# A change to a kernel

A Trainium2 kernel in Tile. Each change is traced through the code before it is run; then its result is given, and at the end why.

## The inputs

From the reference program:

~~~python
kernel_name = 'mk_perceiver_d1_seqx_r4_2cb2ee'
~~~

The reference program's inputs, by name, type and shape:

~~~text
x: float32 [16, 64, 1024]
ctx_4096: float32 [16, 1024, 1024]
L0_xattn_Wq: float32 [1024, 1024]
L0_xattn_Wk: float32 [1024, 256]
L0_xattn_Wv: float32 [1024, 256]
L0_xattn_Wo: float32 [1024, 1024]
L0_attn_wq: float32 [1024, 1024]
L0_attn_bq: float32 [1024]
L0_attn_wk: float32 [1024, 256]
L0_attn_bk: float32 [256]
L0_attn_wv: float32 [1024, 256]
L0_attn_bv: float32 [256]
L0_ffn_w_gate: float32 [2752, 1024]
L0_ffn_w_up: float32 [2752, 1024]
L0_ffn_w_down: float32 [1024, 2752]
L0_ffn_s_gate: float32 [1]
L0_ffn_s_up: float32 [1]
L0_ffn_s_down: float32 [1]
~~~

## The kernel

This version passes the check below.

~~~python
import math
from contextlib import ExitStack
import numpy as np
import concourse.bass as bass
import concourse.tile as tile
from concourse import bass_isa, mybir
from concourse.masks import make_identity
from concourse._compat import with_exitstack
F32 = mybir.dt.float32
BF = mybir.dt.bfloat16
F8 = mybir.dt.float8e4
AF = mybir.ActivationFunctionType
ALU = mybir.AluOpType
AX = mybir.AxisListType
PSUM = bass.MemoryType.PSUM
DRAM = bass.MemoryType.DRAM
P = 128
DIM = 1024
B = 16
NQ = 64
NK = 1024
NT = B * NQ // P
KC = DIM // P
HD = 32
KVD = 256
INTER = 2752
NCH = 8
CW = INTER // NCH
NIC = (INTER + P - 1) // P
LAST = INTER - (NIC - 1) * P
NW = INTER * DIM
EPS = 1e-5
SCALE = HD ** -0.5
SQRT7 = math.sqrt(7.0)
MAGIC = 12582912.0
ARENA = 201.125
@with_exitstack
def kernel_body(
    ctx: ExitStack,
    tc: tile.TileContext,
    x: bass.AP,
    ctxT: bass.AP,
    wq: bass.AP,
    wkv: bass.AP,
    wo: bass.AP,
    wq2: bass.AP,
    wkv2: bass.AP,
    bq: bass.AP,
    bk: bass.AP,
    bv: bass.AP,
    wg: bass.AP,
    wu: bass.AP,
    wd: bass.AP,
    sg: bass.AP,
    su: bass.AP,
    sd: bass.AP,
    rope: bass.AP,
    out: bass.AP,
):
    nc = tc.nc
    const = ctx.enter_context(tc.tile_pool(name="const", bufs=1))
    small = ctx.enter_context(tc.tile_pool(name="small", bufs=6))
    arenap = ctx.enter_context(tc.tile_pool(name="arena", bufs=1))
    ps_t = ctx.enter_context(tc.tile_pool(name="ps_t", bufs=1, space=PSUM))
    ps_m = ctx.enter_context(tc.tile_pool(name="ps_m", bufs=2, space=PSUM))
    ps_w_closed = ExitStack()
    ps_w = ps_w_closed.enter_context(tc.tile_pool(name="ps_w", bufs=1, space=PSUM))
    turns = [0]
    def t_tile(shape, dtype, name, n=None):
        turns[0] ^= 1
        n = turns[0] if n is None else n
        return ps_t.tile(shape, dtype, tag=f"t{n}", name=name)
    def m_tile(name):
        return ps_m.tile([P, 512], F32, tag="m", name=name)
    arena = arenap.tile([P, int(ARENA * 256)], F32, name="arena")
    def place(kb, shape, dtype=F32):
        first, n = round(kb * 256), math.prod(shape) * mybir.dt.size(dtype)
        a = arena[:, first : first + (n + 3) // 4]
        if dtype != F32:
            a = a.bitcast(dtype)
        a = a[:, : math.prod(shape)]
        if len(shape) > 1:
            names = [f"a{i}" for i in range(len(shape))]
            sizes = dict(zip(names[1:], shape[1:]))
            a = a.rearrange(f"p ({' '.join(names)}) -> p {' '.join(names)}", **sizes)
        return a
    class Ring:
        def __init__(self, *kbs):
            self.kbs, self.n = kbs, 0
        def next(self, shape, dtype=F32):
            kb = self.kbs[self.n % len(self.kbs)]
            self.n += 1
            return place(kb, shape, dtype)
    ident = const.tile([P, P], F32, name="ident")
    make_identity(nc, ident)
    ident_b = const.tile([P, P], BF, name="ident_b")
    neg_half = const.tile([P, 1], F32, name="neg_half")
    nc.gpsimd.memset(neg_half, -0.5)
    ones = const.tile([P, HD], F32, name="ones")
    nc.vector.memset(ones, 1.0)
    pick = const.tile([P, 2, HD], F32, name="pick")
    nc.vector.memset(pick, 0.0)
    for g in range(2):
        nc.vector.memset(pick[:, g, g : g + 1], 1.0)
    minus = const.tile([P, P], BF, name="minus")
    nc.vector.memset(minus, -1.0)
    bq_sb = const.tile([P, 8], F32, name="bq_sb")
    bk_sb = const.tile([P, 2], F32, name="bk_sb")
    asum = const.tile([P, 3, 2 * NCH], F32, name="asum")
    tot = const.tile([P, 3], F32, name="tot")
    wmean = const.tile([P, 3], F32, name="wmean")
    inverse = const.tile([P, 3], F32, name="inverse")
    magic = const.tile([P, 2], F32, name="magic")
    for i, c in enumerate((MAGIC, -MAGIC)):
        nc.vector.memset(magic[:, i : i + 1], c)
    wscale = const.tile([P, 3], F32, name="wscale")
    beta = const.tile([P, NT], F32, name="beta")
    cgate = const.tile([P, NT], F32, name="cgate")
    cup = const.tile([P, NT], F32, name="cup")
    dram = ctx.enter_context(tc.tile_pool(name="dram", bufs=1, space=DRAM))
    ternary = [
        [dram.tile([P, INTER], F8, name=f"ternary{m}_{c}") for c in range(NCH)] for m in range(2)
    ]
    ternary_d = dram.tile([NCH, P, INTER], F8, name="ternary2")
    ternary.append([ternary_d[c] for c in range(NCH)])
    tops = [dram.tile([1, 1024], F32, name=f"tops{i}") for i in range(2)]
    def layernorm(dst, src, name):
        made = []
        return [
            lambda: made.append(layernorm_scale(src, name)),
            lambda: nc.vector.tensor_scalar(
                dst, src, made[0][0][:, 0:1], made[0][1], ALU.subtract, ALU.mult
            ),
        ]
    def layernorm_scale(src, name):
        stats = small.tile([P, 2, 6], F32, tag="stats", name=f"st_{name}")
        for i in range(2):
            nc.vector.bn_stats(stats[:, i, :], src[:, bass.ts(i, 512)])
        mv = small.tile([P, 2], F32, tag="mv", name=f"mv_{name}")
        nc.vector.bn_aggr(mv, stats.rearrange("p a b -> p (a b)"))
        ve = small.tile([P, 1], F32, tag="ve", name=f"ve_{name}")
        nc.vector.tensor_scalar_add(ve, mv[:, 1:2], EPS)
        rstd = small.tile([P, 1], F32, tag="rstd", name=f"rs_{name}")
        nc.gpsimd.tensor_tensor(rstd, ve, neg_half, ALU.pow)
        return mv, rstd
    qa = [place(16 * g, [B * 4 * NQ]) for g in range(2)]
    queries = [a.rearrange("p (b r q) -> p b r q", r=4, q=NQ) for a in qa]
    outputs = [a.rearrange("p (t r b q) -> p t r b q", r=4, b=2, q=NQ) for a in qa]
    kv_ring = Ring(32, 40, 48, 56)
    stream = Ring(64, 80)
    x1 = [place(112 + 4 * t, [DIM]) for t in range(NT)]
    xs = [place(kb, [DIM]) for kb in (96, 100, 104, 108, 184, 188, 128, 132)]
    p_ring = Ring(*range(112, 168, 8))
    acc = place(168, [4, 256])
    shift_by = place(176, [1024])
    most = place(180, [1024])
    ws_ring, ternary_at = Ring(184, 195.75), 190.71875
    rs = place(192.25, [256])
    aside = [place(193.25 + g, [256]) for g in range(2)]
    blocks = place(176, [1024])
    turned_top = place(195.25, [HD])
    quarters = most[:, 0:P].rearrange("p (i q) -> p i q", i=4)
    def load_x(dst, t):
        nc.sync.dma_start(dst, x[bass.ts(t, P), :])
    def load(src):
        st = stream.next([KC, 512])
        nc.sync.dma_start(st, src)
        return st
    def load_queries(st, src, engine, pieces):
        n = 4 // pieces
        for i in range(pieces):
            engine.dma_start(st[:, i * n : (i + 1) * n], src[:, i * n : (i + 1) * n])
        return st
    def matmul_steps(out, lhsT, rhs, done):
        made = []
        def piece(first):
            if first:
                made.append(out())
            for k in range(0, 4) if first else range(4, KC):
                nc.tensor.matmul(
                    made[0], lhsT=lhsT(k), rhs=rhs(k), start=(k == 0), stop=(k == KC - 1)
                )
            if not first:
                done(made[0])
        return [lambda: piece(True), lambda: piece(False)]
    wkvs = place(96, [KC, 512])
    first = stream.next([KC, 512])
    for k in range(KC):
        nc.sync.dma_start(first[:, k, :], ctxT[0, 0, :, k, :])
        nc.scalar.dma_start(wkvs[:, k, :], wkv[:, k, :])
    nc.scalar.copy(ident_b, ident)
    for t in range(NT // 2):
        load_x(x1[t], t)
    wqs = [load_queries(place(144, [4, KC, P]), wq[0], nc.sync, 2)]
    second = load(ctxT[0, 1])
    wqs.append(load_queries(place(160, [4, KC, P]), wq[1], nc.sync, 1))
    for t in range(NT // 2, NT):
        load_x(x1[t], t)
    for i, s in enumerate((sg, su, sd)):
        nc.sync.dma_start(wscale[:, i : i + 1], s.to_broadcast([P, 1]))
    nc.sync.dma_start(bq_sb, bq)
    nc.sync.dma_start(bk_sb, bk)
    def transposed(dst, xn, name, tile, engines):
        for i in range(2):
            tp = tile(f"{name}_{i}")
            tp = tp.rearrange("p (k q) -> p k q", k=4)
            for k in range(4):
                nc.tensor.transpose(tp[:, k, :], xn[:, bass.ts(i * 4 + k, P)], ident)
            if engines[i] == "act":
                nc.scalar.copy(dst[i], tp)
            else:
                nc.vector.tensor_copy(dst[i], tp)
    def tt_tile(name):
        return t_tile([P, 512], F32, name)
    n1T = [[place(kb + 8 * i, [4, 512]) for i in range(2)] for kb in (48, 64)]
    n1s = x1
    def transpose1(t):
        cols = bass.ts(t % 4, P)
        dst = [a[:, :, cols] for a in n1T[t // 4]]
        transposed(dst, n1s[t], f"n1p_{t}", tt_tile, ("act", "act"))
    def query(half, g, r, xT):
        dst = queries[g][:, half * 8 : half * 8 + 8, r, :]
        return matmul_steps(
            lambda: m_tile(f"q_{half}_{g}_{r}"),
            lambda k: wqs[g][:, r, k, :],
            lambda k: xT[k // 4][:, k % 4, :],
            lambda ps: nc.scalar.mul(dst, ps.rearrange("p (b q) -> p b q", q=NQ), SCALE),
        )
    ctx_halves = {(0, 0): first, (0, 1): second}
    def load_context(b, h):
        ctx_halves[b, h] = load(ctxT[b, h])
    def project(b):
        kT = kv_ring.next([2, NK])
        v = kv_ring.next([8, KVD])
        key_steps, value_steps = [], []
        def keys(h, g):
            return matmul_steps(
                lambda: m_tile(f"k_{b}_{h}_{g}"),
                lambda k: wkvs[:, k, bass.ts(g, P)],
                lambda k: ctx_halves[b, h][:, k, :],
                lambda ps: nc.scalar.copy(kT[:, g, bass.ts(h, 512)], ps),
            )
        def values(h, kt):
            ps = m_tile(f"v_{b}_{h}_{kt}")
            for k in range(KC):
                nc.tensor.matmul(
                    ps[:, :KVD],
                    lhsT=ctx_halves[b, h][:, k, bass.ts(kt, P)],
                    rhs=wkvs[:, k, KVD:],
                    start=(k == 0),
                    stop=(k == KC - 1),
                )
            nc.scalar.copy(v[:, h * 4 + kt, :], ps[:, :KVD])
        for h in range(2):
            key_steps.append(keys(h, 0) + keys(h, 1))
            value_steps.append([lambda h=h, kt=kt: values(h, kt) for kt in range(4)])
        return kT, v, key_steps, value_steps
    def project_first(kT, v):
        keys = [m_tile(f"k_first_{g}") for g in range(2)]
        vs = [ps_w.tile([P, 2, 2, 256], F32, tag=f"w{h}", name=f"v_first_{h}") for h in range(2)]
        for k in range(KC):
            for g in range(2):
                nc.tensor.matmul(
                    keys[g],
                    lhsT=wkvs[:, k, bass.ts(g, P)],
                    rhs=first[:, k, :],
                    start=(k == 0),
                    stop=(k == KC - 1),
                )
            for kt in range(4):
                nc.tensor.matmul(
                    vs[kt // 2][:, kt % 2, 0, :],
                    lhsT=first[:, k, bass.ts(kt, P)],
                    rhs=wkvs[:, k, KVD:],
                    start=(k == 0),
                    stop=(k == KC - 1),
                )
        for g in range(2):
            nc.scalar.copy(kT[:, g, 0:512], keys[g])
        for h in range(2):
            nc.scalar.copy(v[:, 2 * h : 2 * h + 2, :], vs[h][:, :, 0, :])
    wd_flat = wd.rearrange("i h -> (i h)").rearrange("(c p f) -> c p f", c=NCH, p=P)
    HALF = INTER // 2
    pieces_of_w = [(m, c) for m in range(3) for c in range(2 * NCH)]
    loaded = []
    def half_of(a, c):
        return a[:, (c % 2) * HALF : (c % 2 + 1) * HALF]
    def weight_source(m, c):
        whole = wd_flat[c // 2] if m == 2 else (wg, wu)[m][c // 2].rearrange("p k o -> p (k o)")
        return half_of(whole, c)
    def load_piece(i):
        if i < 2 * len(pieces_of_w):
            m, c = pieces_of_w[i % len(pieces_of_w)]
            st = ws_ring.next([HALF])
            nc.sync.dma_start(st, weight_source(m, c))
            loaded.append((i, m, c, st))
    def treat_piece():
        if not loaded:
            return
        i, m, c, st = loaded.pop(0)
        if i < len(pieces_of_w):
            nc.scalar.activation(st, st, AF.Abs, accum_out=asum[:, m, c : c + 1])
        else:
            nc.scalar.activation(
                st, st, AF.Identity, scale=inverse[:, m : m + 1], bias=magic[:, 0:1]
            )
            q = place(ternary_at, [HALF], F8)
            nc.scalar.activation(q, st, AF.Sign, bias=magic[:, 1:2], saturate=False)
            nc.sync.dma_start(half_of(ternary[m][c // 2], c), q)
        if i + 2 not in (len(pieces_of_w), len(pieces_of_w) + 1):
            load_piece(i + 2)
    def thresholds():
        nc.vector.tensor_reduce(tot, asum, AX.X, ALU.add)
        nc.gpsimd.partition_all_reduce(wmean, tot, P, bass_isa.ReduceOp.add)
    def thresholds_end():
        nc.vector.tensor_scalar_mul(wmean, wmean, 1.0 / NW)
        nc.vector.tensor_scalar_add(inverse, wmean, EPS)
        nc.vector.reciprocal(inverse, inverse)
        nc.vector.tensor_tensor(wscale, wscale, wmean, ALU.mult)
        for i in range(2):
            load_piece(len(pieces_of_w) + i)
    def in_parts(to, m):
        rest = small.tile([P, 32], F32, tag="rest")
        rest = rest[:, : math.prod(m.shape[1:])].rearrange("p (a b) -> p a b", b=m.shape[2])
        nc.vector.tensor_copy(to[:, :, :, 0], m)
        nc.vector.tensor_tensor(rest, m, to[:, :, :, 0], ALU.subtract)
        nc.vector.tensor_copy(to[:, :, :, 1], rest)
        nc.vector.tensor_tensor(to[:, :, :, 2], rest, to[:, :, :, 1], ALU.subtract)
    class Unit:
        def __init__(self, n, kT, v):
            self.n, self.b, self.g, self.kT, self.v = n, n // 2, n % 2, kT, v
            self.pts = []
        def by_key(self, i):
            ws = [
                ps_w.tile([P, 2, 2, 256], F32, tag=f"w{h}", name=f"t_{self.n}_{i}_{h}")
                for h in range(2)
            ]
            for a in range(2):
                for jj in range(4):
                    rows = bass.ts(jj, HD)
                    nc.tensor.matmul(
                        ws[jj // 2][:, jj % 2, a, :],
                        lhsT=self.kT[rows, self.g, bass.ts(i * 2 + a, P)],
                        rhs=qa[self.g][rows, bass.ts(self.b, 256)],
                        start=True,
                        stop=True,
                    )
            pt = p_ring.next([4, 2, 256])
            self.pts.append(pt)
            for turn in range(2):
                mine, other = turn, 1 - turn
                nc.scalar.copy(pt[:, 2 * mine : 2 * mine + 2], ws[mine])
                m = most[:, bass.ts(other, 512)].rearrange("p (j c) -> p j c", j=2)
                w = ws[other]
                if i == 0:
                    nc.vector.tensor_reduce(m, w.rearrange("p j a c -> p j c a"), AX.X, ALU.max)
                else:
                    for a in range(2):
                        nc.vector.tensor_tensor(m, w[:, :, a], m, ALU.max)
        def reduce(self):
            nc.vector.transpose(blocks, most)
            top = small.tile([P, HD], F32, tag="top", name=f"top_{self.n}")
            nc.vector.tensor_reduce(
                top, blocks.rearrange("p (b k) -> p b k", k=HD), AX.X, ALU.max
            )
            for i in range(4):
                nc.vector.transpose(quarters[0:HD, i, :], top[bass.ts(i, HD), :])
            nc.vector.tensor_reduce(
                turned_top[0:HD], quarters[0:HD].rearrange("p i q -> p q i"), AX.X, ALU.max
            )
        def spread(self):
            row = tops[self.n % 2]
            nc.scalar.dma_start(row.rearrange("o (n c) -> (o n) c", n=HD), turned_top[0:HD])
        def everywhere(self):
            nc.scalar.dma_start(shift_by, tops[self.n % 2].to_broadcast([P, 1024]))
        def exponentials(self, i):
            pt = self.pts[i]
            by = shift_by.rearrange("p (j c) -> p j c", j=4)[:, :, None, :]
            nc.vector.tensor_tensor(pt, pt, by.to_broadcast([P, 4, 2, 256]), ALU.subtract)
            nc.scalar.activation(pt, pt, AF.Exp)
            if i == 0:
                nc.gpsimd.tensor_tensor(acc, pt[:, :, 0], pt[:, :, 1], ALU.add)
            else:
                for a in range(2):
                    nc.gpsimd.tensor_tensor(acc, acc, pt[:, :, a], ALU.add)
        def values(self, waves):
            if waves[0] == 0:
                self.po = t_tile([P, 512], F32, f"o_{self.n}", 0)
            for i in waves:
                for a in range(2):
                    kt = i * 2 + a
                    for jj in range(4):
                        nc.tensor.matmul(
                            self.po[bass.ts(jj, HD), 0:256],
                            lhsT=self.v[:, kt, bass.ts(self.g * 4 + jj, HD)],
                            rhs=self.pts[i][:, jj, a, :],
                            start=(kt == 0),
                            stop=(kt == 7),
                        )
        def finish(self):
            for jj in range(4):
                nc.tensor.matmul(
                    self.po[bass.ts(jj, HD), 256:512],
                    lhsT=ones,
                    rhs=acc[:, jj, :],
                    start=True,
                    stop=True,
                )
            nc.vector.reciprocal(rs, self.po[:, 256:512])
            view = outputs[self.g][:, self.b // 2]
            split = lambda a: a.rearrange("p (r q) -> p r q", q=NQ)
            if self.b % 2 == 0:
                nc.vector.tensor_tensor(aside[self.g], self.po[:, 0:256], rs, ALU.mult)
            else:
                nc.vector.tensor_tensor(
                    view[:, :, 1, :], split(self.po[:, 0:256]), split(rs), ALU.mult
                )
                nc.gpsimd.tensor_copy(view[:, :, 0, :], split(aside[self.g]))
    wos = []
    def project_out(t, h):
        cols = bass.ts(h, 512)
        return matmul_steps(
            lambda: m_tile(f"wo_{t}_{h}"),
            lambda k: outputs[k // 4][:, t, k % 4, :, :],
            lambda k: wos[h][:, k, :],
            lambda ps: nc.vector.tensor_tensor(xs[t][:, cols], ps, xs[t][:, cols], ALU.add),
        )
    n2T = [[place(kb, [4, 512]) for kb in kbs] for kbs in ((136, 144), (48, 56))]
    n2_ring = Ring(180, 176)
    n2s = {}
    kT2 = place(112, [2, B, NQ])
    v2 = place(120, [NT, KVD])
    sh2_ring = Ring(152, 154)
    oS = place(156, [2, 4, 2, NQ])
    sS = place(160, [4, 2, NQ])
    parts2 = [place(162 + 2 * i, [8, 4, HD], BF) for i in range(2)]
    p2_ring = Ring(136, 144)
    biased_ring = Ring(172, 174)
    turned_ring = Ring(168, 170)
    rope_sb = place(192.25, [2 * NQ])
    bv_sb = place(192.75, [KVD])
    wkvs2 = place(32, [KC, 512])
    wqs2 = []
    swap = [(i + HD // 2) % HD for i in range(HD)]
    def norm2(t):
        n2s[t] = n2_ring.next([DIM])
        for step in layernorm(n2s[t], xs[t], f"n2_{t}"):
            step()
    def transpose2(t, tile):
        half, tl = t // 4, t % 4
        cols = bass.ts(tl, P)
        transposed([a[:, :, cols] for a in n2T[half]], n2s[t], f"n2p_{t}", tile, ("act", "dve"))
    def rotary(dst, ps, bias):
        split = lambda a: a.rearrange("p (b q) -> p b q", q=NQ)
        cos, sin = (
            rope_sb[:, None, i * NQ : (i + 1) * NQ].to_broadcast([P, 8, NQ]) for i in range(2)
        )
        biased, turned = biased_ring.next([512]), turned_ring.next([512])
        nc.scalar.activation(biased, ps, AF.Identity, bias=bias)
        nc.vector.stream_shuffle(turned, biased, swap)
        nc.vector.tensor_tensor(split(turned), split(turned), sin, ALU.mult)
        nc.gpsimd.tensor_tensor(split(biased), split(biased), cos, ALU.mult)
        nc.gpsimd.tensor_tensor(dst, split(biased), split(turned), ALU.add)
    def project2(half):
        bs = slice(half * 8, half * 8 + 8)
        def chunk(name, dst, w, col, bias):
            return matmul_steps(
                lambda: m_tile(f"{name}_{half}"),
                lambda k: w(k, col),
                lambda k: n2T[half][k // 4][:, k % 4, :],
                lambda ps: rotary(dst, ps, bias),
            )
        def values(tl):
            ps = m_tile(f"v2_{half}_{tl}")
            for k in range(KC):
                nc.tensor.matmul(
                    ps[:, :KVD],
                    lhsT=n2T[half][k // 4][:, k % 4, bass.ts(tl, P)],
                    rhs=wkvs2[:, k, KVD:],
                    start=(k == 0),
                    stop=(k == KC - 1),
                )
            nc.vector.tensor_tensor(v2[:, half * 4 + tl, :], ps[:, :KVD], bv_sb, ALU.add)
        steps = []
        kv_weight = lambda k, g: wkvs2[:, k, bass.ts(g, P)]
        for g in range(2):
            steps += chunk(f"k2_{g}", kT2[:, g, bs, :], kv_weight, g, bk_sb[:, g : g + 1])
        steps += [lambda tl=tl: values(tl) for tl in range(4)]
        for g in range(2):
            for r in range(4):
                n = g * 4 + r
                steps += chunk(
                    f"q2_{n}",
                    queries[g][:, bs, r, :],
                    lambda k, r, g=g: wqs2[g][:, r, k, :],
                    r,
                    bq_sb[:, n : n + 1],
                )
        return steps
    class Tile2:
        def __init__(self, t, w):
            self.t, self.w = t, w
        def by_query(self):
            t = self.t
            s = self.w.rearrange("p j (c k) -> p j c k", k=NQ)
            for c in range(8):
                b2, g, rp = c // 4, c // 2 % 2, c % 2
                for jj in range(4):
                    rows = bass.ts(jj, HD)
                    nc.tensor.matmul(
                        s[:, jj, c, :],
                        lhsT=qa[g][rows, bass.ds((2 * t + b2) * 256 + rp * P, P)],
                        rhs=kT2[rows, g, 2 * t + b2, :],
                        start=True,
                        stop=True,
                    )
            top = small.tile([P, 4, 8], F32, tag="top32", name=f"top2_{t}")
            nc.vector.tensor_reduce(top, s, AX.X, ALU.max)
            self.top = top
        def shift(self):
            in_parts(parts2[self.t % 2], self.top.rearrange("p j c -> p c j"))
        def turn(self):
            tp = t_tile([P, 8 * P], BF, f"shp2_{self.t}")
            for c in range(8):
                nc.tensor.transpose(
                    tp[:, bass.ts(c, P)],
                    parts2[self.t % 2][:, c].rearrange("p j k -> p (j k)"),
                    ident_b,
                )
            self.sh = sh2_ring.next([2, 2, 256], BF)
            nc.scalar.copy(self.sh.rearrange("p b g c -> p (b g c)"), tp)
        def by_key(self):
            t = self.t
            s = self.w.rearrange("p j (g c) -> p j g c", g=2)
            for b2 in range(2):
                for jj in range(4):
                    rows = bass.ts(jj, HD)
                    nc.tensor.matmul(
                        self.w[bass.ts(b2, NQ), jj, :],
                        lhsT=minus[rows, 0:NQ],
                        rhs=self.sh[rows, b2].rearrange("p g c -> p (g c)"),
                        start=True,
                        stop=False,
                    )
            for g in range(2):
                for b2 in range(2):
                    for jj in range(4):
                        rows = bass.ts(jj, HD)
                        b = 2 * t + b2
                        nc.tensor.matmul(
                            s[bass.ts(b2, NQ), jj, g, :],
                            lhsT=kT2[rows, g, b, :],
                            rhs=qa[g][rows, bass.ts(b, 256)],
                            start=False,
                            stop=(g == 1),
                        )
            self.p = p2_ring.next([4, 2, 256])
            nc.scalar.activation(
                self.p.rearrange("p j g c -> p (j g c)"),
                self.w.rearrange("p j c -> p (j c)"),
                AF.Exp,
                scale=SCALE,
            )
        def values(self):
            t, p, w = self.t, self.p, self.w
            for g in range(2):
                for jj in range(4):
                    for b2 in range(2):
                        rows = bass.ts(b2, NQ)
                        nc.tensor.matmul(
                            w[bass.ts(jj, HD), b2, bass.ts(g, 256)],
                            lhsT=v2[rows, t, bass.ts(g * 4 + jj, HD)],
                            rhs=p[rows, jj, g, :],
                            start=True,
                            stop=True,
                        )
            for g in range(2):
                for jj in range(4):
                    for b2 in range(2):
                        rows = bass.ts(b2, NQ)
                        nc.tensor.matmul(
                            w[bass.ts(jj, HD), 2 + b2, 0:256],
                            lhsT=pick[rows, g, :],
                            rhs=p[rows, jj, g, :],
                            start=(g == 0),
                            stop=(g == 1),
                        )
            for b2 in range(2):
                nc.scalar.copy(
                    oS[:, :, :, b2, :], w[:, b2].rearrange("p (g r q) -> p g r q", g=2, q=NQ)
                )
            nc.scalar.copy(
                sS.rearrange("p r b q -> p b r q"),
                w[:, 2:4, 0:256].rearrange("p b (r q) -> p b r q", q=NQ),
            )
        def finish(self):
            t, w = self.t, self.w
            flat = lambda a: a.rearrange("p b q -> p (b q)")
            for r in range(4):
                nc.tensor.transpose(w[:, 2, bass.ts(r, P)], flat(sS[:, r]), ident)
            for g in range(2):
                for r in range(4):
                    nc.tensor.transpose(w[:, g, bass.ts(r, P)], flat(oS[:, g, r]), ident)
            rt = small.tile([P, 4, 4, 2], F32, tag="rt", name=f"rt_{t}")
            nc.vector.reciprocal(
                rt, w[:, 2].rearrange("p (r j c) -> p r j c", r=4, j=4)[:, :, :, 0:2]
            )
            done = oS.rearrange("p g r b q -> p g (r b q)")
            for g in range(2):
                nc.vector.tensor_tensor(
                    done[:, g].rearrange("p (j r d) -> p r j d", j=4, r=4),
                    w[:, g].rearrange("p (r j d) -> p r j d", r=4, j=4),
                    rt[:, :, :, g : g + 1].to_broadcast([P, 4, 4, HD]),
                    ALU.mult,
                )
            nc.gpsimd.tensor_tensor(xs[t], xs[t], done.rearrange("p g c -> p (g c)"), ALU.add)
    xn3_at, xq_at = 180, 166
    xqT = [
        place(kb, [KC, P], BF)
        for kb in (176, 178, 193.75, 195.75, 168.5, 170.5, 93.9375, 28)
    ]
    inter = [
        place(kb, [INTER]) for kb in (48, 58.75, 69.5, 80.25, 0, 10.75, 136, 146.75)
    ]
    wb_ring = Ring(32, 34.6875, 37.375, 40.0625, 91.25, 42.75)
    relu_ring = Ring(45.4375, 192.25)
    prod_ring = Ring(172.5, 174)
    wds = [place(112 + c if c < 16 else 6 + c, [DIM], F8) for c in range(NIC)]
    q_ring = Ring(157.5, 162.875)
    qT_ring = Ring(48, 59)
    xq3 = {}
    wbs = {}
    def quantize(t):
        xn = place(xn3_at, [DIM])
        statistics, normalize = layernorm(xn, xs[t], f"n3_{t}")
        b = beta[:, t : t + 1]
        rb = small.tile([P, 1], F32, tag="rb", name=f"rb_{t}")
        def magnitude():
            normalize()
            nc.vector.tensor_reduce(b, xn, AX.X, ALU.add, apply_absolute_value=True)
        def rounded():
            nc.vector.tensor_scalar_mul(b, b, 1.0 / DIM)
            nc.vector.tensor_scalar_add(rb, b, EPS)
            nc.vector.reciprocal(rb, rb)
            nc.vector.tensor_scalar(xn, xn, SQRT7, rb, ALU.mult, ALU.mult)
            nc.vector.tensor_scalar(xn, xn, -8.0, 7.0, ALU.max, ALU.min)
            xq3[t] = place(xq_at, [DIM], BF)
            nc.vector.tensor_scalar(xq3[t], xn, MAGIC, MAGIC, ALU.add, ALU.subtract)
            nc.gpsimd.tensor_tensor(cgate[:, t : t + 1], b, wscale[:, 0:1], ALU.mult)
            nc.gpsimd.tensor_tensor(cup[:, t : t + 1], b, wscale[:, 1:2], ALU.mult)
        return [statistics, magnitude, rounded]
    def transpose3(t):
        tp = t_tile([P, KC, P], BF, f"xqp_{t}")
        for k in range(KC):
            nc.tensor.transpose(tp[:, k, :], xq3[t][:, bass.ts(k, P)], ident_b)
        nc.scalar.copy(xqT[t], tp)
    def fetch(n):
        wbs[n] = []
        for i in range(2):
            q = wb_ring.next([KC, CW], F8)
            nc.sync.dma_start(q.rearrange("p k o -> p (k o)"), ternary[i][n % NCH])
            wbs[n].append(q)
    def gate_up(n, t, banks):
        c = n % NCH
        relu, prod = relu_ring.next([CW]), prod_ring.next([CW])
        for i in range(2):
            ps = banks(i)
            for k in range(KC):
                nc.tensor.matmul(
                    ps[:, :CW],
                    lhsT=xqT[t][:, k, :],
                    rhs=wbs[n][i][:, k, :],
                    start=(k == 0),
                    stop=(k == KC - 1),
                )
            if i == 0:
                nc.scalar.activation(relu, ps[:, :CW], AF.Relu, scale=cgate[:, t : t + 1])
        nc.vector.scalar_tensor_tensor(
            prod, ps[:, :CW], cup[:, t : t + 1], relu, ALU.mult, ALU.mult
        )
        nc.gpsimd.tensor_tensor(inter[t][:, bass.ts(c, CW)], prod, relu, ALU.mult)
    cos_down, q8, qTs = {}, {}, {}
    def quantize8(t):
        gamma = small.tile([P, 1], F32, tag="gamma", name=f"gamma_{t}")
        rg = small.tile([P, 1], F32, tag="rg", name=f"rg_{t}")
        def magnitude():
            nc.vector.tensor_reduce(gamma, inter[t], AX.X, ALU.max, apply_absolute_value=True)
            nc.vector.tensor_scalar_add(rg, gamma, EPS)
            nc.vector.reciprocal(rg, rg)
        def scale():
            nc.vector.tensor_scalar(inter[t], inter[t], 127.0, rg, ALU.mult, ALU.mult)
        def rounded():
            q8[t] = q_ring.next([INTER], BF)
            nc.vector.tensor_scalar(q8[t], inter[t], MAGIC, MAGIC, ALU.add, ALU.subtract)
            co = small.tile([P, 1], F32, tag="co", name=f"co_{t}")
            nc.vector.tensor_scalar(co, gamma, 1.0 / 127.0, wscale[:, 2:3], ALU.mult, ALU.mult)
            cos_down[t] = co
        return [magnitude, scale, rounded]
    def fetch_down():
        wd_rows = ternary_d.rearrange("c p f -> (c p f)").rearrange("(i h) -> i h", h=DIM)
        nc.gpsimd.memset(wds[NIC - 1][LAST:], 0.0)
        for c0, c1 in ((0, 16), (16, NIC - 1)):
            nc.sync.dma_start(
                place(112 if c0 == 0 else 22, [c1 - c0, DIM], F8),
                wd_rows[c0 * P : c1 * P].rearrange("(c p) h -> p c h", p=P),
            )
        nc.sync.dma_start(wds[NIC - 1][:LAST], wd_rows[(NIC - 1) * P :])
    def transpose8(t):
        def piece(c0):
            if c0 == 0:
                qTs[t] = qT_ring.next([NIC, P], BF)
                nc.gpsimd.memset(qTs[t][LAST:, NIC - 1, :], 0.0)
            q, qT = q8[t], qTs[t]
            n = min(8, NIC - c0)
            tp = t_tile([P, 8, P], BF, f"qp_{t}_{c0}")
            full = n if c0 + n < NIC else n - 1
            for c in range(full):
                nc.tensor.transpose(tp[:, c, :], q[:, bass.ts(c0 + c, P)], ident_b)
            if full < n:
                nc.tensor.transpose(tp[:LAST, full, :], q[:, (NIC - 1) * P :], ident_b)
            nc.scalar.copy(qT[:, c0 : c0 + full, :], tp[:, :full, :])
            if full < n:
                nc.scalar.copy(qT[:LAST, NIC - 1, :], tp[:LAST, full, :])
        return [lambda c0=c0: piece(c0) for c0 in range(0, NIC, 8)]
    def down(t, h, inside=None):
        cols = bass.ts(h, 512)
        ps = m_tile(f"d_{t}_{h}")
        for c in range(NIC):
            nc.tensor.matmul(
                ps,
                lhsT=qTs[t][:, c, :],
                rhs=wds[c][:, cols],
                start=(c == 0),
                stop=(c == NIC - 1),
            )
            if inside and c == NIC // 2:
                inside()
        nc.vector.scalar_tensor_tensor(
            xs[t][:, cols], ps, cos_down[t], xs[t][:, cols], ALU.mult, ALU.add
        )
        nc.sync.dma_start(out[bass.ts(t, P), cols], xs[t][:, cols])
    fillers = []
    def fill(n=1):
        for _ in range(n):
            if fillers:
                fillers.pop(0)()
    with tc.manual_schedule():
        kT, v, key_steps, value_steps = project(0)
        project_first(kT, v)
        norms = [layernorm(n1s[t], x1[t], f"n1_{t}") for t in range(NT)]
        for t in range(NT + 1):
            if t < NT:
                norms[t][0]()
            if t:
                norms[t - 1][1]()
        for i in range(2):
            load_piece(i)
        for t in range(NT // 2):
            key_steps[1][t]()
            transpose1(t)
        unit, last = Unit(0, kT, v), None
        for half in range(2):
            for g in range(2):
                for r in range(4):
                    for step in query(half, g, r, n1T[half]):
                        step()
                    if half == 0 and g == 1:
                        transpose1(4 + r)
                    if half == 1 and r % 2 == 0:
                        unit.by_key(2 * g + r // 2)
                    treat_piece()
                    if half == 1 and g == 1 and r == 2:
                        unit.reduce()
        unit.spread()
        load_context(1, 0)
        fillers += value_steps[1]
        unit.everywhere()
        tiles = [(kT, v)]
        for n in range(2 * B):
            b = n // 2
            if n % 2 == 0:
                fill(len(fillers))
                if b + 1 < B:
                    load_context(b + 1, 1)
                    kT, v, key_steps, value_steps = project(b + 1)
                    tiles.append((kT, v))
                    for h in range(2):
                        fillers += key_steps[h] + value_steps[h]
                else:
                    for t in range(4):
                        load_x(xs[t], t)
                    nc.sync.dma_start(wkvs2, wkv2)
                    for h in range(2):
                        for t in (4, 5):
                            fillers += project_out(t, h)
                    for t in (0, 1):
                        for h in range(2):
                            fillers += project_out(t, h)
                        fillers += [lambda t=t: norm2(t)]
            following = Unit(n + 1, *tiles[(n + 1) // 2]) if n + 1 < 2 * B else None
            for i in range(4):
                if following:
                    following.by_key(i)
                    if i == 3:
                        following.reduce()
                if n < 8 or i % 2 == 0 and (n, i) != (8, 0) or i == 3 and n % 2 == 1:
                    treat_piece()
                if n == 8 and i < 2:
                    (thresholds, thresholds_end)[i]()
                if i == 1 and n % 2 == 1:
                    if b + 2 < B:
                        load_context(b + 2, 0)
                    elif b + 2 == B:
                        wos.append(load(wo[0]))
                fill()
                if i == 1:
                    unit.exponentials(0)
                if i == 2:
                    unit.exponentials(2)
                    unit.values((0, 1))
                if i == 3:
                    unit.values((2, 3))
                if following and i == 3:
                    following.spread()
                fill()
                if following and i == 3:
                    following.everywhere()
                if last and i == 0:
                    last.finish()
                if i == 1:
                    unit.exponentials(1)
                if i == 2:
                    unit.exponentials(3)
            if n == 2 * B - 4:
                for t in (4, 5):
                    load_x(xs[t], t)
            if n == 2 * B - 3:
                wos.append(load(wo[1]))
            if n == 2 * B - 2:
                for t in (6, 7):
                    load_x(xs[t], t)
            last, unit = unit, following
        fill(len(fillers))
        for t in (2, 3):
            for h in range(2):
                fillers += project_out(t, h)
            fillers += [lambda t=t: (transpose2(t - 2, m_tile), norm2(t))]
        fill(3)
        last.finish()
        fill(len(fillers))
        for h in range(2):
            fillers += project_out(6, h)
        fillers += [lambda: transpose2(2, m_tile)]
        for h in range(2):
            fillers += project_out(7, h)
        fill(len(fillers))
        transpose2(3, m_tile)
        nc.sync.dma_start(rope_sb, rope)
        nc.sync.dma_start(bv_sb, bv.to_broadcast([P, KVD]))
        for g in range(2):
            wqs2.append(load_queries(stream.next([4, KC, P]), wq2[g], nc.sync, 1))
        for p in parts2:
            nc.gpsimd.memset(p, 0.0)
        for n, step in enumerate(project2(0)):
            step()
            if n % 2 == 1 and n < 8:
                norm2(4 + n // 2)
            if n % 2 == 1 and 2 < n < 10:
                transpose2(4 + n // 2 - 1, tt_tile)
        fillers += project2(1)
        ps_w_closed.close()
        ps_w2 = ps_w_closed.enter_context(tc.tile_pool(name="ps_w2", bufs=1, space=PSUM))
        w = ps_w2.tile([P, 4, 512], F32, name="w2")
        fill(2)
        for t in range(NT):
            two = Tile2(t, w)
            late = t >= NT // 2
            if t == NT // 2 - 2:
                for n in range(2):
                    fetch(n)
            if t == NT // 2:
                fill(len(fillers))
                fetch(2)
                steps = [(n, tt) for n in range(NCH) for tt in range(NT // 2)]
                steps[:12] = [s for s in steps[:12] if s[1] < 3] + [(n, 3) for n in range(3)]
                def beside(n, tt):
                    gate_up(n, tt, lambda i: m_tile(f"gu_{n}_{tt}_{i}"))
                    if tt == NT // 2 - 1:
                        fetch(n + 3)
                fillers += [lambda s=s: beside(*s) for s in steps]
                fill(2)
            pieces = quantize(t - 1) if t else []
            def piece():
                if pieces:
                    pieces.pop(0)()
            two.by_query()
            fill()
            two.shift()
            fill()
            two.turn()
            fill()
            piece()
            if late:
                fill()
            piece()
            two.by_key()
            fill()
            piece()
            if late:
                fill()
            two.values()
            fill()
            two.finish()
            if t:
                transpose3(t - 1)
            if t % 4 < 2 or late:
                fill()
        fill(len(fillers))
        pieces = quantize(NT - 1)
        pieces[0]()
        steps = [(n, t) for n in range(NCH, 2 * NCH) for t in range(NT // 2, NT)]
        steps[:12] = [s for s in steps[:12] if s[1] < NT - 1] + [s for s in steps[:12] if s[1] == NT - 1]
        beside = {9 + 2 * i: step for i, step in enumerate(sum(map(quantize8, range(4)), []))}
        beside[0] = lambda: (pieces[1](), fetch_down())
        beside[2] = pieces[2]
        beside[6] = lambda: transpose3(NT - 1)
        for t in range(2):
            for i, step in enumerate(transpose8(t)):
                beside[14 + 8 * t + 2 * i] = step
            beside[20 + 8 * t] = lambda t=t: (down(t, 0), down(t, 1))
        more = None
        for i, (n, t) in enumerate(steps):
            if i == 2:
                ps_w_closed.close()
                more = ctx.enter_context(tc.tile_pool(name="ps_g", bufs=4, space=PSUM))
            if more:
                gate_up(n, t, lambda j: more.tile([P, 512], F32, tag="g", name=f"g_{n}_{t}_{j}"))
            else:
                gate_up(n, t, lambda j: m_tile(f"gu_{n}_{t}_{j}"))
            if i in beside:
                beside[i]()
            if t == NT - 1 and n + 3 < 2 * NCH:
                fetch(n + 3)
        for step in transpose8(2):
            step()
        for t in range(2, NT):
            if t + 2 < NT:
                for step in quantize8(t + 2):
                    step()
            down(t, 0)
            following = transpose8(t + 1) if t + 1 < NT else []
            for step in following[:2]:
                step()
            down(t, 1, following[2] if following else None)
def _rope_constants():
    inv = np.float32(1.0) / np.float32(10000.0) ** (
        np.arange(0, HD, 2, dtype=np.float32) / np.float32(HD)
    )
    ang = np.arange(NQ, dtype=np.float32)[:, None] * inv.astype(np.float32)[None, :]
    rows = np.arange(P) % (HD // 2)
    sign = np.where(np.arange(P) % HD < HD // 2, -1.0, 1.0).astype(np.float32)
    cos, sin = np.cos(ang).astype(np.float32), np.sin(ang).astype(np.float32)
    return np.concatenate([cos.T[rows], sin.T[rows] * sign[:, None]], axis=1)
def _query_weights(w):
    return w.reshape(KC, P, 2, 4, 4, HD).transpose(2, 1, 4, 0, 3, 5).reshape(2, P, 4, KC, P)
def _kv_weights(wk, wv):
    return np.concatenate([wk, wv], axis=1).reshape(KC, P, 512).transpose(1, 0, 2)
def _up_weights(w):
    return w.reshape(NCH, CW, KC, P).transpose(0, 3, 2, 1)
def kernel(**inputs):
    import concourse.bacc as bacc
    from concourse.bass_utils import run_bass_kernel_spmd
    a = {k: np.asarray(v) for k, v in inputs.items()}
    arrays = {
        "x": a["x"].reshape(B * NQ, DIM),
        "ctxT": a["ctx_4096"].reshape(B, 2, 512, KC, P).transpose(0, 1, 4, 3, 2),
        "wq": _query_weights(a["L0_xattn_Wq"]),
        "wkv": _kv_weights(a["L0_xattn_Wk"], a["L0_xattn_Wv"]),
        "wo": a["L0_xattn_Wo"]
        .reshape(2, 4, 4, HD, 2, 512)
        .transpose(4, 1, 3, 0, 2, 5)
        .reshape(2, P, 8, 512),
        "wq2": _query_weights(a["L0_attn_wq"]),
        "wkv2": _kv_weights(a["L0_attn_wk"], a["L0_attn_wv"]),
        "bq": a["L0_attn_bq"].reshape(2, 4, 4, HD).transpose(1, 3, 0, 2).reshape(P, 8),
        "bk": a["L0_attn_bk"].reshape(2, P).T,
        "bv": a["L0_attn_bv"].reshape(1, KVD),
        "wg": _up_weights(a["L0_ffn_w_gate"]),
        "wu": _up_weights(a["L0_ffn_w_up"]),
        "wd": a["L0_ffn_w_down"].T,
        "sg": a["L0_ffn_s_gate"].reshape(1, 1),
        "su": a["L0_ffn_s_up"].reshape(1, 1),
        "sd": a["L0_ffn_s_down"].reshape(1, 1),
        "rope": _rope_constants(),
    }
    arrays = {f"in_{k}": np.ascontiguousarray(v) for k, v in arrays.items()}
    nc = bacc.Bacc("TRN2", target_bir_lowering=False, num_devices=1)
    args = [
        nc.dram_tensor(k, v.shape, mybir.dt.from_np(v.dtype), kind="ExternalInput").ap()
        for k, v in arrays.items()
    ]
    args.append(nc.dram_tensor("out_0", (B * NQ, DIM), F32, kind="ExternalOutput").ap())
    with tile.TileContext(nc) as tc:
        kernel_body(tc, *args)
    r = run_bass_kernel_spmd(nc, [arrays], core_ids=[0])
    return r.results[0]["out_0"].reshape(B, NQ, DIM)
~~~

## The check

Each version is built for the chip and then run in the instruction-level simulator with its race detector on. The run must end, and the outputs must be finite and agree with the reference within bounds. A version can fail by a data race, a semaphore race, a deadlock, NaN or inf, wrong values, a read of memory that it has not written, or a refusal by the build. The simulator fills memory that was never written with NaN and refuses most reads of bytes that still belong to an earlier tile. Tile gives a tile its slot at its first write; tiles of one tag take their slots in the order in which the code first writes them, while other ready work may be reordered; a deadlock over slots is found when the kernel is built.

## Change 1, to the kernel above

~~~diff
--- before.py
+++ after.py
@@ -711,16 +711,9 @@
                 qTs[t] = qT_ring.next([NIC, P], BF)
                 nc.gpsimd.memset(qTs[t][LAST:, NIC - 1, :], 0.0)
             q, qT = q8[t], qTs[t]
-            n = min(8, NIC - c0)
-            tp = t_tile([P, 8, P], BF, f"qp_{t}_{c0}")
-            full = n if c0 + n < NIC else n - 1
-            for c in range(full):
-                nc.tensor.transpose(tp[:, c, :], q[:, bass.ts(c0 + c, P)], ident_b)
-            if full < n:
-                nc.tensor.transpose(tp[:LAST, full, :], q[:, (NIC - 1) * P :], ident_b)
-            nc.scalar.copy(qT[:, c0 : c0 + full, :], tp[:, :full, :])
-            if full < n:
-                nc.scalar.copy(qT[:LAST, NIC - 1, :], tp[:LAST, full, :])
+            for c in range(c0, min(c0 + 8, NIC)):
+                w = P if c < NIC - 1 else LAST
+                (nc.sync.dma_start(qT[:, c, :], q[:, c * P : c * P + P], transpose=True) if w == P else None)
         return [lambda c0=c0: piece(c0) for c0 in range(0, NIC, 8)]
     def down(t, h, inside=None):
         cols = bass.ts(h, 512)
~~~

### Trace

1. The diff has one hunk, in `transpose8.piece`. Removed: the `t_tile` allocation (PSUM tags t0/t1), the TensorE transposes of `q` against `ident_b` including the short one onto `tp[:LAST, full, :]`, and the two ScalarE copies into `qT`, one of them into `qT[:LAST, NIC - 1, :]`. Added: a loop over c from c0 to min(c0+8, NIC), with `w = P if c < NIC - 1 else LAST`, and a sync-queue transposing DMA from `q[:, c*P : c*P+P]` to `qT[:, c, :]` only where `w == P`, otherwise `None`. The memset of `qTs[t][LAST:, NIC - 1, :]` stays.

2. Constants. INTER = 2752, so NIC = (2752 + 127) // 128 = 22 and LAST = 2752 - 21*128 = 64. The pieces start at c0 = 0, 8, 16. The first covers c = 0..7, the middle c = 8..15, the last c = 16..21. For c = 0..20, w = 128 and a DMA is issued. At c = 21, w = 64, 64 != 128, and the expression evaluates to `None`.

3. Is each DMA legal? The source is SBUF bf16 [128, 128], the destination SBUF bf16 [128, 128]. The Trainium skill's page on DMA requires an HWDGE issuer, an SBUF destination, a 2-byte dtype, a partition count that is a multiple of 16 and 32-byte alignment. The issuer is `nc.sync`, the dtype is BF and there are 128 partitions. The destination is at 48 KiB or 59 KiB of the arena plus c*256 bytes, a multiple of 32 when the arena base is; the pool pads its slots, so it should be. The source starts at 157.5 or 162.875 KiB: 161280 and 166784 bytes, both multiples of 32, and c*256 keeps that. The last source slice, c = 20, ends at column 2688, inside 2752. No accumulate and no cast is present. Nothing printed gives a cause for refusal.

4. Are two transposing streams in flight together? Every added transpose is on `nc.sync`, and no other `transpose=True` occurs in the kernel. The skill's corruption needs two descriptor streams, and here there is one. The plain loads and stores beside it are not transposes. There is no remote traffic.

5. Ordering of the new DMAs. They read `q8[t]`, written by VectorE in `rounded`, and write `qT`, which the matmuls in `down` read. All are views of the tracked tile `arena`, so the framework generates the waits, including those against the earlier readers of inter[0] and inter[1] under the ring slots. The ring reuse by t = 2 of slot 48 waits in the same way for the matmuls of `down(0, ...)`. The removed PSUM tiles had no hand-written wait attached; tags t0 and t1 simply see fewer tiles. This place closes by the dependency tracking.

6. Orientation. `nc.tensor.transpose(tp[:, c, :], q[...], ident_b)` gave tp[feature, token]. A DMA transpose of a [token, feature] block into `qT[:, c, :]` gives [feature, token] too. For chunks 0..20 the values match what was there.

7. Who writes `qT[:64, 21, :]` now? The memset covers partitions 64..127 only. The removed line `nc.scalar.copy(qT[:LAST, NIC - 1, :], tp[:LAST, full, :])` was the only writer of partitions 0..63. The added loop skips c = 21. So no instruction writes these rows for any t.

8. Who reads them? `down` runs `for c in range(NIC)` with `lhsT=qTs[t][:, c, :]` and `rhs=wds[c][:, cols]`. At c = 21 all 128 partitions are contracted. `wds[21][:LAST]` is loaded from `wd_rows`, so real ternary weights meet the stale rows. They are not masked out.

9. Would this be an unwritten read or another tile's bytes? For t = 0 the slot is at 48 KiB, and chunk 21 begins 21*256 = 5376 bytes in, at 53.25 KiB, and ends at 53.5 KiB. `inter[0]` lies at 48 to 58.75 KiB, so these bytes are its fp32 columns 1344..1407, written by `gate_up` for c = 3 and c = 4 and rewritten by `scale`. For t = 1 the slot is 59 KiB and chunk 21 is 64.25 to 64.5 KiB, inside `inter[1]` (58.75 to 69.5), columns 1408..1471. Both were written, and both belong to the single tile `arena`, so neither the never-written fill nor the earlier-tile refusal applies. Even t reuse 48 and odd t reuse 59, so the stale bytes stay for every later tile.

10. What do those bytes mean as bf16? Each fp32 value splits into a high half, which reads as a rounded-down version of the value (up to 127 in size), and a low half, made of the low 16 mantissa bits. The `scale` step multiplies by 127 and by `rg`, so for nonzero values the low bits are effectively arbitrary. In the low half, bits 14..7 act as the bf16 exponent. All ones occurs about once in 256 and gives NaN or inf.

11. Count. Partitions 0..63 times 64 fp32 columns gives 4096 low halves per slot. About half the entries may be zero from Relu, which leaves about 2000 arbitrary patterns and around 8 with exponent 255. The chance of none is well below one in a thousand per slot. A NaN entry times any weight, a zero included, is NaN; inf times a zero ternary weight is NaN too. The affected token gets NaN or inf across its row of 512 outputs in `ps`.

12. Does it reach the output? `scalar_tensor_tensor(xs[t][:, cols], ps, cos_down[t], xs[t][:, cols], ALU.mult, ALU.add)` carries the NaN through to `out`. Even without any NaN, exponents near 2^120 would wreck the values, but the non-finite case comes with it.

13. Weighing. The DMAs for chunks 0..20 look legal and ordered. The skipped chunk 21 is certain on every schedule and leaves fp32 residue read as bf16. NaN or inf is expected at the first `down(0, 0)`; finite but wrong values are the fallback, and a refusal of the SBUF-to-SBUF transpose is a smaller possibility. The forecast is NaN or inf.

Verdict before the run: it produces NaN or inf (chance of passing: 2 in 100).

### Result

The version produced NaN or inf.

~~~text
NonfiniteError: the PE array's copy of I-9969's weights has 9 nan elements, 0.054931640625%
~~~

## Trying a fix

Step 7 found it, and step 11 estimated the count: the 9 nan elements are 0.0549% of a 128 by 128 weight block, likely `qTs[0][:, 21, :]`. A repair must write `qT[:LAST, NIC - 1, :]`; only the `else None` arm needs changing.

~~~diff
--- before.py
+++ after.py
@@ -714,5 +714,10 @@
             for c in range(c0, min(c0 + 8, NIC)):
                 w = P if c < NIC - 1 else LAST
-                (nc.sync.dma_start(qT[:, c, :], q[:, c * P : c * P + P], transpose=True) if w == P else None)
+                if w == P:
+                    nc.sync.dma_start(qT[:, c, :], q[:, c * P : c * P + P], transpose=True)
+                else:
+                    tp = t_tile([P, 8, P], BF, f"qp_{t}_{c0}")
+                    nc.tensor.transpose(tp[:w, 0, :], q[:, c * P :], ident_b)
+                    nc.scalar.copy(qT[:w, c, :], tp[:w, 0, :])
         return [lambda c0=c0: piece(c0) for c0 in range(0, NIC, 8)]
     def down(t, h, inside=None):
~~~

The short chunk again fills partitions 0 to 63 of chunk 21, and the memset fills the rest, so all 22 chunks hold defined values. The 21 full chunks stay DMA transposes. The PSUM tile has the same shape and tags as before, one per token tile, so no space is added. The remaining risk is the orientation or ordering of the DMA transposes, which the earlier failure may have hidden; a pass is likelier than not. Chance of passing: 86 in 100.

The patched version passed the check.

The pass confirms that giving partitions 0 to 63 of chunk 21 a writer closes the fault, with the 21 full-width DMA transposes kept; the patched version was not run on a chip. The patch cures the fault. It gives up the change's removal of TensorE, PSUM and ScalarE work for the short chunk.

## Why change 1 failed

The deciding rule comes from the code: `down` contracts all 128 partitions at the last chunk, so each of them needs a value written for that chunk. Before the change the short `nc.scalar.copy` supplied the first `LAST` partitions and the memset the others. A chip would be harmed too (not run), since the missing write leaves residue there and real `wds[NIC - 1][:LAST]` weights multiply it.

The trace in hindsight. The forecast was right. Step 7 decided it by finding no writer for the first 64 partitions of the last chunk; steps 9 to 11 turned that into NaN instead of a never-written read. Recounted: 5376 / 4 = 1344, 5632 / 4 = 1408, and 161280 and 166784 divide by 32. Step 11's half-zero share was a guess. The run got past the build, which settles step 13's doubt about a refusal there. The patched version, which keeps the SBUF-to-SBUF transposes on `nc.sync`, supports step 6's orientation in the simulator.

To carry over. When full-width DMA transposes replace a transpose path with a short last chunk, check that the short chunk still has a writer on every partition the matmul contracts. In a reused arena, stale fp32 read as bf16 can be NaN without any never-written read.
